# Chained attention: full-partition row gathers and stores, with the carried row reloaded from the partial-sum table in DRAM

A Trainium2 kernel in raw Bass, reviewed for correctness before it was run.

## The reference

~~~python
import numpy as np
import jax
import jax.numpy as jnp
def _softmax(x, axis=-1):
    return jax.nn.softmax(x, axis=axis)
def _gelu(x):
    return jax.nn.gelu(x, approximate=True)
def _silu(x):
    return jax.nn.silu(x)
def _sigmoid(x):
    return jax.nn.sigmoid(x)
def _layernorm(x, axis=-1, eps=1e-05):
    m = jnp.mean(x, axis=axis, keepdims=True)
    v = jnp.var(x, axis=axis, keepdims=True)
    return (x - m) / jnp.sqrt(v + eps)
def _scatter_add(tgt, idx, src, axis=0):
    return tgt.at[idx].add(src)
def _segment_sum(src, seg, n):
    return jax.ops.segment_sum(src, seg, n)
kernel_name = 'mk_gnn_ffn_d1_gnn_r8_027913'
def setup_inputs(seed: int=0):
    np.random.seed(seed)
    _w = jnp.asarray
    def _rec_inputs():
        import jax
        import jax.numpy as jnp
        _gk = jax.random.key(seed)
        x = -0.0003713 + 1 * jax.random.normal(jax.random.fold_in(_gk, 1), (6250, 256), jnp.float32)
        src = jax.random.randint(jax.random.fold_in(_gk, 2), (100000,), 0, 6250, jnp.int32)
        dst = jnp.minimum((6250 * jax.random.uniform(jax.random.fold_in(_gk, 3), (100000,)) ** 2.0).astype(jnp.int32), 49999)
        _o = jnp.argsort(dst, stable=True)
        src = src[_o]
        dst = dst[_o]
        return (x, src, dst)
    x, src, dst = _rec_inputs()
    def _L0_gnn_setup():
        import jax, jax.numpy as jnp
        import numpy as np
        N_NODES = 6250
        N_EDGES = 100000
        IN_FEAT = 256
        OUT_FEAT = 64
        NHEAD = 4
        ALPHA = 0.2
        key = jax.random.key(seed)
        k_x, k_e, k_w, k_al, k_ar = jax.random.split(key, 5)
        x = jax.random.normal(k_x, (N_NODES, IN_FEAT), dtype=jnp.float32)
        edge = jax.random.randint(k_e, (2, N_EDGES), 0, N_NODES, dtype=jnp.int64)
        stdv_w = np.sqrt(6.0 / (IN_FEAT + OUT_FEAT * NHEAD))
        W = jax.random.uniform(k_w, (IN_FEAT, OUT_FEAT * NHEAD), minval=-stdv_w, maxval=stdv_w, dtype=jnp.float32)
        stdv_a = np.sqrt(6.0 / (NHEAD + OUT_FEAT))
        a_l = jax.random.uniform(k_al, (1, NHEAD, OUT_FEAT), minval=-stdv_a, maxval=stdv_a, dtype=jnp.float32)
        a_r = jax.random.uniform(k_ar, (1, NHEAD, OUT_FEAT), minval=-stdv_a, maxval=stdv_a, dtype=jnp.float32)
        return {'x': x, 'edge': edge, 'W': W, 'a_l': a_l, 'a_r': a_r}
    _L0_gnn_all = _L0_gnn_setup()
    _L0_gnn_in = {k: v for k, v in _L0_gnn_all.items() if k in ('W', 'a_l', 'a_r')}
    del _L0_gnn_all
    def _L0_ffn_setup():
        import jax, jax.numpy as jnp
        import numpy as np
        B, N, D = (16, 512, 256)
        NUM_EXPERTS, TOP_K, HEADS = (4, 2, 4)
        N_EDGES = 131072
        LN_EPS = 1e-05
        def _layernorm(x, g, b):
            mu = x.mean(-1, keepdims=True)
            var = ((x - mu) ** 2).mean(-1, keepdims=True)
            return (x - mu) * jax.lax.rsqrt(var + LN_EPS) * g + b
        def _forward(x, edge_index, W_gat, att_src, att_dst, b_gat, ln_gamma, ln_beta, W1, b1, W2, b2):
            Bc, Nc, Dc = x.shape
            M = Bc * Nc
            x_flat = x.reshape(M, Dc)
            h = (x_flat @ W_gat).reshape(M, HEADS, NUM_EXPERTS)
            loops = jnp.arange(M, dtype=edge_index.dtype)
            src = jnp.concatenate([edge_index[0], loops])
            dst = jnp.concatenate([edge_index[1], loops])
            a_src = (h * att_src).sum(-1)
            a_dst = (h * att_dst).sum(-1)
            e = jax.nn.leaky_relu(a_src[src] + a_dst[dst], negative_slope=0.2)
            e_max = jax.ops.segment_max(e, dst, num_segments=M)
            ee = jnp.exp(e - e_max[dst])
            denom = jax.ops.segment_sum(ee, dst, num_segments=M)
            alpha = ee / (denom[dst] + 1e-16)
            msg = h[src] * alpha[:, :, None]
            agg = jax.ops.segment_sum(msg, dst, num_segments=M).reshape(M, HEADS * NUM_EXPERTS) + b_gat
            scores = _layernorm(agg, ln_gamma, ln_beta).reshape(M, HEADS, NUM_EXPERTS).mean(1)
            scores = scores.reshape(Bc, Nc, NUM_EXPERTS)
            topk_s, topk_i = jax.lax.top_k(scores, TOP_K)
            w = jax.nn.softmax(topk_s, axis=-1)
            out = jnp.zeros_like(x)
            for ei in range(NUM_EXPERTS):
                g = jnp.where(topk_i == ei, w, 0.0).sum(-1)
                hh = jax.nn.gelu(x @ W1[ei] + b1[ei], approximate=False)
                out = out + g[..., None] * (hh @ W2[ei] + b2[ei])
            return out
        key = jax.random.key(seed)
        ks = jax.random.split(key, 8)
        s = 0.05
        return {'x': jax.random.normal(ks[0], (B, N, D), jnp.float32), 'W_gat': jax.random.normal(ks[1], (D, HEADS * NUM_EXPERTS), jnp.float32) * s, 'att_src': jax.random.normal(ks[2], (HEADS, NUM_EXPERTS), jnp.float32) * s, 'att_dst': jax.random.normal(ks[3], (HEADS, NUM_EXPERTS), jnp.float32) * s, 'b_gat': jnp.zeros((HEADS * NUM_EXPERTS,), jnp.float32), 'ln_gamma': jnp.ones((HEADS * NUM_EXPERTS,), jnp.float32), 'ln_beta': jnp.zeros((HEADS * NUM_EXPERTS,), jnp.float32), 'W1': jax.random.normal(ks[4], (NUM_EXPERTS, D, 2 * D), jnp.float32) * s, 'b1': jnp.zeros((NUM_EXPERTS, 2 * D), jnp.float32), 'W2': jax.random.normal(ks[5], (NUM_EXPERTS, 2 * D, D), jnp.float32) * s, 'b2': jnp.zeros((NUM_EXPERTS, D), jnp.float32), 'edge_index': jax.random.randint(ks[6], (2, N_EDGES), 0, B * N, jnp.int32)}
    _L0_ffn_all = _L0_ffn_setup()
    _L0_ffn_in = {k: v for k, v in _L0_ffn_all.items() if k in ('W_gat', 'att_src', 'att_dst', 'b_gat', 'ln_gamma', 'ln_beta', 'W1', 'b1', 'W2', 'b2', 'edge_index')}
    del _L0_ffn_all
    return {'x': x, 'src': src, 'dst': dst, 'L0_gnn_W': _L0_gnn_in['W'], 'L0_gnn_a_l': _L0_gnn_in['a_l'], 'L0_gnn_a_r': _L0_gnn_in['a_r'], 'L0_ffn_W_gat': _L0_ffn_in['W_gat'], 'L0_ffn_att_src': _L0_ffn_in['att_src'], 'L0_ffn_att_dst': _L0_ffn_in['att_dst'], 'L0_ffn_b_gat': _L0_ffn_in['b_gat'], 'L0_ffn_ln_gamma': _L0_ffn_in['ln_gamma'], 'L0_ffn_ln_beta': _L0_ffn_in['ln_beta'], 'L0_ffn_W1': _L0_ffn_in['W1'], 'L0_ffn_b1': _L0_ffn_in['b1'], 'L0_ffn_W2': _L0_ffn_in['W2'], 'L0_ffn_b2': _L0_ffn_in['b2'], 'L0_ffn_edge_index': _L0_ffn_in['edge_index']}
def reference(x, src, dst, L0_gnn_W, L0_gnn_a_l, L0_gnn_a_r, L0_ffn_W_gat, L0_ffn_att_src, L0_ffn_att_dst, L0_ffn_b_gat, L0_ffn_ln_gamma, L0_ffn_ln_beta, L0_ffn_W1, L0_ffn_b1, L0_ffn_W2, L0_ffn_b2, L0_ffn_edge_index):
    import jax
    import jax.numpy as jnp
    def _L0_gnn_ref(x, edge, W, a_l, a_r):
        import jax, jax.numpy as jnp
        import numpy as np
        N_NODES = 6250
        N_EDGES = 100000
        IN_FEAT = 256
        OUT_FEAT = 64
        NHEAD = 4
        ALPHA = 0.2
        N = x.shape[0]
        H, F = (a_l.shape[1], a_l.shape[2])
        h = (x @ W).reshape(N, H, F)
        h_l = (a_l * h).sum(-1)
        h_r = (a_r * h).sum(-1)
        row, col = (edge[0], edge[1])
        e = jax.nn.leaky_relu(h_l[row] + h_r[col], ALPHA)
        m = jax.lax.stop_gradient(jax.ops.segment_max(e, row, num_segments=N))
        ex = jnp.exp(e - m[row])
        denom = jax.ops.segment_sum(ex, row, num_segments=N)[row]
        att = ex / jnp.maximum(denom, jnp.asarray(1e-16, ex.dtype))
        msg = att[:, :, None] * h[col]
        out = jax.ops.segment_sum(msg, row, num_segments=N)
        return out.reshape(N, H * F)
    def _L0_ffn_ref(x, W_gat, att_src, att_dst, b_gat, ln_gamma, ln_beta, W1, b1, W2, b2, edge_index):
        import jax, jax.numpy as jnp
        import numpy as np
        B, N, D = (16, 512, 256)
        NUM_EXPERTS, TOP_K, HEADS = (4, 2, 4)
        N_EDGES = 131072
        LN_EPS = 1e-05
        def _layernorm(x, g, b):
            mu = x.mean(-1, keepdims=True)
            var = ((x - mu) ** 2).mean(-1, keepdims=True)
            return (x - mu) * jax.lax.rsqrt(var + LN_EPS) * g + b
        def _forward(x, edge_index, W_gat, att_src, att_dst, b_gat, ln_gamma, ln_beta, W1, b1, W2, b2):
            Bc, Nc, Dc = x.shape
            M = Bc * Nc
            x_flat = x.reshape(M, Dc)
            h = (x_flat @ W_gat).reshape(M, HEADS, NUM_EXPERTS)
            loops = jnp.arange(M, dtype=edge_index.dtype)
            src = jnp.concatenate([edge_index[0], loops])
            dst = jnp.concatenate([edge_index[1], loops])
            a_src = (h * att_src).sum(-1)
            a_dst = (h * att_dst).sum(-1)
            e = jax.nn.leaky_relu(a_src[src] + a_dst[dst], negative_slope=0.2)
            e_max = jax.ops.segment_max(e, dst, num_segments=M)
            ee = jnp.exp(e - e_max[dst])
            denom = jax.ops.segment_sum(ee, dst, num_segments=M)
            alpha = ee / (denom[dst] + 1e-16)
            msg = h[src] * alpha[:, :, None]
            agg = jax.ops.segment_sum(msg, dst, num_segments=M).reshape(M, HEADS * NUM_EXPERTS) + b_gat
            scores = _layernorm(agg, ln_gamma, ln_beta).reshape(M, HEADS, NUM_EXPERTS).mean(1)
            scores = scores.reshape(Bc, Nc, NUM_EXPERTS)
            topk_s, topk_i = jax.lax.top_k(scores, TOP_K)
            w = jax.nn.softmax(topk_s, axis=-1)
            out = jnp.zeros_like(x)
            for ei in range(NUM_EXPERTS):
                g = jnp.where(topk_i == ei, w, 0.0).sum(-1)
                hh = jax.nn.gelu(x @ W1[ei] + b1[ei], approximate=False)
                out = out + g[..., None] * (hh @ W2[ei] + b2[ei])
            return out
        return _forward(x, edge_index, W_gat, att_src, att_dst, b_gat, ln_gamma, ln_beta, W1, b1, W2, b2)
    edge_index = jnp.stack([src, dst])
    x = x + _L0_gnn_ref(_layernorm(x, axis=-1), edge_index, L0_gnn_W, L0_gnn_a_l, L0_gnn_a_r)
    x = x + _L0_ffn_ref(_layernorm(x, axis=-1)[None], L0_ffn_W_gat, L0_ffn_att_src, L0_ffn_att_dst, L0_ffn_b_gat, L0_ffn_ln_gamma, L0_ffn_ln_beta, L0_ffn_W1, L0_ffn_b1, L0_ffn_W2, L0_ffn_b2, L0_ffn_edge_index)[0]
    return x
_drawn_inputs = setup_inputs
def setup_inputs(seed=0):
    import zlib
    import numpy as np
    out = dict(_drawn_inputs(seed))
    spreads = {'L0_ffn_b_gat': (0.0, 0.1),
     'L0_ffn_ln_gamma': (1.0, 0.2),
     'L0_ffn_ln_beta': (0.0, 0.1),
     'L0_ffn_b1': (0.0, 0.1),
     'L0_ffn_b2': (0.0, 0.1)}
    factors = {}
    for name, (base, spread) in spreads.items():
        noise = np.random.default_rng([zlib.crc32(name.encode()), seed]).standard_normal(out[name].shape)
        drawn = base * np.exp(spread * noise) if base else spread * noise
        out[name] = jnp.asarray(drawn.astype(out[name].dtype))
    for name, factor in factors.items():
        out[name] = (out[name] * factor).astype(out[name].dtype)
    return out
~~~

## The kernel before

This version passed the check below.

Parts that the change does not touch are left out, as marked.

~~~python
import numpy as np
from contextlib import ExitStack
import concourse.bass as bass
from concourse import mybir
from concourse.alu_op_type import AluOpType as ALU
F32 = mybir.dt.float32
F16 = mybir.dt.float16
BF16 = mybir.dt.bfloat16
I32 = mybir.dt.int32
ACT = mybir.ActivationFunctionType
AX_X = mybir.AxisListType.X
P = 128
LANE_BITS = 7
HEADS = 4
UNIT2 = 64
BIG = 1e30
SLOPE = 0.2
TINY = 1e-16
EPS = 1e-5
ROW_BITS = 13
COL_BITS = 13
CODE_BASE = 0x3C000000
LAST_CODE = 2.0 - 2.0 ** -10
NOWHERE = 1 << 20
# ... lines 25 to 39 left out
class Semaphores:
    def __init__(self, nc):
        self.nc, self.held = nc, []
    def new(self, name):
        self.held.append(self.nc.alloc_semaphore(name))
# ... lines 45 to 49 left out
SLOT_BITS = 17
SLOTS = 1 << (SLOT_BITS - LANE_BITS)
# ... lines 52 to 55 left out
HOME, TURNED = range(0, SLOT_BITS - LANE_BITS), range(LANE_BITS, SLOT_BITS)
# ... lines 57 to 81 left out
STAGES = SLOT_BITS * (SLOT_BITS + 1) // 2
OPERATIONS = sum(2 if turn is None or whole else 4 for turn, whole, *_ in network())
# ... lines 84 to 118 left out
class Sort:
    def __init__(self, nc, top, q, ctx, tag, edges, key_dram, val_dram, n_nodes, c):
        def sb(name, s, dt=F32):
            return ctx.enter_context(nc.sbuf_tensor(f"{tag}_{name}", s, dt))
# ... lines 123 to 131 left out
        self.psum = ctx.enter_context(nc.psum_tensor(f"{tag}_turned", [P, SLOTS], F32))
# ... lines 133 to 213 left out
class RunIndex:
    def __init__(self, nc, ctx, tag, J, n_tiles):
        def sb(name, s, dt=F32):
            return ctx.enter_context(nc.sbuf_tensor(f"{tag}_{name}", s, dt))
        T = n_tiles
# ... lines 219 to 223 left out
class Runs:
    def __init__(self, nc, top, q, ctx, tag, index, sorted_code, c):
        def sb(name, s, dt=F32):
            return ctx.enter_context(nc.sbuf_tensor(f"{tag}_{name}", s, dt))
        def sem(name):
            return top.new(f"{tag}_{name}")
        def ps(name):
            return ctx.enter_context(nc.psum_tensor(f"{tag}_{name}", [P, 512], F32))
        J, T = index.J, index.T
        self.index, self.J, self.T, self.c, self.sorted = index, J, T, c, sorted_code
        self.relaid = J != SLOTS
        if self.relaid:
            self.code = sb("run_code", [P, J])
            self.flat = nc.dram_tensor(f"{tag}_flat", [P * SLOTS], F32, kind="Internal").ap()
# ... lines 238 to 255 left out
    def vector(self, v):
# ... lines 257 to 271 left out
        B = 8
# ... lines 273 to 329 left out
class Spread:
    def __init__(self, nc, top, q, ctx, tag, runs, own, own_edge, own_table):
        def sb(name, s, dt=F32):
            return ctx.enter_context(nc.sbuf_tensor(f"{tag}_{name}", s, dt))
        def sem(name):
            return top.new(f"{tag}_{name}")
        J = runs.J
        self.runs, self.own, self.own_table, self.J = runs, own, own_table, J
        self.own_edge = own_edge
        self.starts = nc.dram_tensor(f"{tag}_starts", [P * J, HEADS], F32, kind="Internal").ap()
# ... lines 340 to 350 left out
    def gpsimd(self, g):
# ... lines 352 to 359 left out
        g.indirect_dma_start(self.row0[:, :], None, self.own_table,
                             bass.IndirectOffsetOnAxis(ap=runs.row0_idx[:, 0:1], axis=0),
                             bounds_check=T * P - 1, oob_is_err=False).then_inc(self.s_row0, 16)
    def vector(self, v):
        runs = self.runs
# ... lines 365 to 377 left out
class Attend:
    RING = 3
    def __init__(self, nc, top, q, ctx, tag, runs, own_edge, carry, table, D, unit, dve_heads):
        def sb(name, s, dt=F32):
            return ctx.enter_context(nc.sbuf_tensor(f"{tag}_{name}", s, dt))
        def sem(name):
            return top.new(f"{tag}_{name}")
        J, U, W = runs.J, unit, D + 2 * HEADS
# ... lines 386 to 388 left out
        self.sums = nc.dram_tensor(f"{tag}_sums", [P * J, W], F32, kind="Internal").ap()
# ... lines 390 to 398 left out
    def gpsimd(self, g):
        U, TW = self.U, self.D + HEADS
        for u in range(self.units):
            z = u % self.RING
            if u >= self.RING:
                g.wait_ge(self.s_stored[z], 16 * (u // self.RING))
            for k in range(U):
                g.indirect_dma_start(self.ring[z][:, k, 0:TW], None, self.table,
                                     bass.IndirectOffsetOnAxis(ap=self.runs.col[:, u * U + k:u * U + k + 1], axis=0))\
                    .then_inc(self.s_rows[z], 16)
    def sync(self, sp):
        U = self.U
        sums = self.sums.rearrange("(p j) w -> p j w", p=P)
        for u in range(self.units):
            z = u % self.RING
            sp.wait_ge(self.s_scanned, u + 1)
            if self.dve_heads < HEADS:
                sp.wait_ge(self.s_high, u + 1)
            sp.dma_start(sums[:, u * U:(u + 1) * U, :], self.ring[z][:, :, :]).then_inc(self.s_stored[z], 16)
        for z in range(self.RING):
            sp.wait_ge(self.s_stored[z], 16 * len(range(z, self.units, self.RING)))
    def vector(self, v):
        U, D, F, W, runs = self.U, self.D, self.F, self.W, self.runs
# ... lines 422 to 426 left out
        for u in range(self.units):
            rows, z = self.ring[u % self.RING], u % self.RING
            high, prior = self.high[u % 2], self.high[1 - u % 2]
            new = runs.newrun[:, u * U:(u + 1) * U]
            v.wait_ge(self.s_rows[z], 16 * U * (u // self.RING + 1))
            q.step(v.tensor_tensor(self.score[:, :, :], self.own_edge[:, :, u * U:(u + 1) * U],
                                   rows[:, :, D:D + HEADS].rearrange("p u h -> p h u"), ALU.add))
# ... lines 434 to 478 left out
    def scalar(self, a):
        U, D, F = self.U, self.D, self.F
# ... lines 481 to 491 left out
class Collect:
    SPACE = (3 + 4 * HEADS) * P
    def __init__(self, nc, top, q, ctx, tag, runs, att, acc, c, space, psum=None, stored=()):
        def sb(name, s, dt=F32):
            return ctx.enter_context(nc.sbuf_tensor(f"{tag}_{name}", s, dt))
        def sem(name):
            return top.new(f"{tag}_{name}")
        def ps(name):
            return ctx.enter_context(nc.psum_tensor(f"{tag}_{name}", [P, 512], F32))
        self.runs, self.att, self.acc, self.c, self.stored = runs, att, acc, c, stored
        W = att.W
# ... lines 503 to 515 left out
    def gpsimd(self, g):
        runs, att, T = self.runs, self.att, self.runs.T
        limit = att.sums.shape[0] - 1
        for s_stored, value in self.stored:
            g.wait_ge(s_stored, value)
        g.wait_ge(self.s_blank, 1)
        g.indirect_dma_start(self.tail[:, :], None, att.sums,
                             bass.IndirectOffsetOnAxis(ap=runs.fix_idx[:, 0:1], axis=0),
                             bounds_check=limit, oob_is_err=False).then_inc(self.s_tail, 16)
        g.wait_ge(self.s_fixed, 1)
        g.indirect_dma_start(att.sums, bass.IndirectOffsetOnAxis(ap=runs.fix_idx[:, 0:1], axis=0),
                             self.part[:, :], None, bounds_check=limit, oob_is_err=False).then_inc(self.s_put, 16)
        g.wait_ge(self.s_blank, 2)
        g.wait_ge(self.s_put, 16)
        for t in range(T):
            g.indirect_dma_start(self.acc[:, t, :], None, att.sums,
                                 bass.IndirectOffsetOnAxis(ap=runs.end_idx[:, t:t + 1], axis=0),
                                 bounds_check=limit, oob_is_err=False).then_inc(self.s_acc, 16)
        g.wait_ge(self.s_acc, 16 * T)
    def vector(self, v):
# ... lines 536 to 564 left out
        v.sem_inc(self.s_linked, 1)
        v.wait_ge(self.s_tail, 16)
        do(v.tensor_tensor(self.new_top[:, :], self.top[:, :], self.tail[:, D + HEADS:W], ALU.max))
        q.step(v.tensor_tensor(self.two[:, 0, :], self.top[:, :], self.new_top[:, :], ALU.subtract))
# ... lines 569 to 607 left out
def add_attended(nc, tag, x, acc):
    T, D = x.shape[1], x.shape[2]
    F = D // HEADS
    with ExitStack() as ctx:
        recip = ctx.enter_context(nc.sbuf_tensor(f"{tag}_recip", [P, T, HEADS], F32))
        s_v = ctx.enter_context(nc.semaphore(f"{tag}_add"))
# ... lines 614 to 627 left out
class Experts:
    BT = 7
    def __init__(self, nc, ctx, xnT, w1_dram, b1_dram, w2_dram, n_tiles):
        E, DIM, HID = w1_dram.shape
# ... lines 632 to 635 left out
        def sb(name, s, dt=F32):
            return ctx.enter_context(nc.sbuf_tensor(f"ffn_{name}", s, dt))
        def sem(name):
            return ctx.enter_context(nc.semaphore(f"ffn_{name}"))
# ... lines 640 to 642 left out
        self.products = nc.dram_tensor("products", [E, n_tiles * P, DIM], F32, kind="Internal").ap()
        self.psH = [ctx.enter_context(nc.psum_tensor(f"ffn_psH{i}", [P, 2, 512], F32)) for i in range(2)]
        self.psY = [ctx.enter_context(nc.psum_tensor(f"ffn_psY{i}", [P, 512], F32)) for i in range(4)]
        self.s_w, self.s_h, self.s_hid, self.s_y, self.s_prod = sem("w"), sem("h"), sem("hid_made"), sem("y"), sem("prod")
        self.s_kept = [sem("kept0"), sem("kept1")]
    def sync(self, sp):
        E, K = self.E, self.K
# ... lines 650 to 723 left out
class Mix:
    def __init__(self, nc, ctx, c, gate, products, b2_dram, x_dram, out_dram):
# ... lines 726 to 729 left out
        def sb(name, s, dt=F32):
            return ctx.enter_context(nc.sbuf_tensor(f"mix_{name}", s, dt))
        def sem(name):
            return ctx.enter_context(nc.semaphore(f"mix_{name}"))
# ... lines 734 to 737 left out
        self.psG = [ctx.enter_context(nc.psum_tensor(f"mix_psG{i}", [P, 512], F32)) for i in range(2)]
        self.psT = [ctx.enter_context(nc.psum_tensor(f"mix_psT{i}", [P, 512], F32)) for i in range(2)]
# ... lines 740 to 743 left out
    def sync(self, sp):
        B, T, N = self.B, self.T, self.N
# ... lines 746 to 755 left out
    def scalar(self, a):
# ... lines 757 to 761 left out
        B, T, N = self.B, self.T, self.N
# ... lines 763 to 771 left out
    def tensor(self, pe):
        pe.wait_ge(self.s_b2, 16)
        for t in range(self.T + 1):
# ... lines 775 to 778 left out
            if t >= 1:
# ... lines 780 to 782 left out
                pe.matmul(self.psG[(t - 1) % 2][:, 0:self.DIM], self.gateT[:, (t - 1) % 2, :], self.b2[:, :],
                          start=True, stop=True).then_inc(self.s_bias, 1)
    def vector(self, v):
        B, E = self.B, self.E
        v.wait_ge(self.s_in, 16)
        for t in range(self.T):
# ... lines 789 to 793 left out
            for e in range(E):
                v.wait_ge(self.s_v, t * self.PER + e + 1)
                v.scalar_tensor_tensor(out=self.x[:, t, :], in0=self.ring[z][:, t % B, e, :], scalar=self.gate[:, t, e:e + 1],
                                       in1=self.x[:, t, :], op0=ALU.mult, op1=ALU.add).then_inc(self.s_v, 1)
class Histogram:
    def __init__(self, nc, top, q, ctx, tag, code, J, n_tiles, c):
        def sb(name, s, dt=F32):
            return ctx.enter_context(nc.sbuf_tensor(f"{tag}_{name}", s, dt))
        def sem(name):
            return top.new(f"{tag}_{name}")
        def ps(name):
            return ctx.enter_context(nc.psum_tensor(f"{tag}_{name}", [P, 512], F32))
        T = n_tiles
# ... lines 807 to 815 left out
    def vector(self, v):
# ... lines 817 to 829 left out
        B = 8
# ... lines 831 to 863 left out
    def tensor(self, pe):
# ... lines 865 to 874 left out
        pe.wait_ge(self.s_cnt_sb, 1)
        pe.matmul(self.ps_pre[:, 0:T], c["before"][:, :], self.count[:, :], start=True, stop=True)
        pe.matmul(self.ps_pre[:, T:2 * T], c["ones"][:, :], self.count[:, :], start=True, stop=True)\
            .then_inc(self.s_pre, 1)
def divide(q, v, whole, rest, quotient, spare, d):
# ... lines 880 to 887 left out
        do(v.tensor_scalar(rest, rest, 0.0 if step < 0 else float(d), step, op, ALU.mult))
        do(v.tensor_tensor(quotient, quotient, rest, ALU.add))
    do(v.scalar_tensor_tensor(out=rest, in0=quotient, scalar=-float(d), in1=whole, op0=ALU.mult, op1=ALU.add))
LIVE = P - 1
GROUPS = 3
WIDE = 33
CHAINS = GROUPS * WIDE
UNIT_STEPS = 30
class ChainIndex:
    def __init__(self, nc, ctx, tag, edges, n_tiles):
        def sb(name, s, dt=F32):
            return ctx.enter_context(nc.sbuf_tensor(f"{tag}_{name}", s, dt))
        self.steps = -(-edges // (LIVE * CHAINS))
        self.M, self.T, self.chunks = self.steps * LIVE, n_tiles, self.steps * CHAINS
        self.slots = self.M * CHAINS
        self.rows = LIVE * self.chunks
        M, T = self.M, n_tiles
        self.col, self.end_lane = sb("col", [P, self.chunks], I32), sb("end_lane", [P, self.chunks], F16)
        self.newrun, self.endrun = sb("newrun", [WIDE, GROUPS, M], BF16), sb("endrun", [WIDE, GROUPS, M], BF16)
        self.end_idx, self.start_idx = sb("end_idx", [P, T], I32), sb("start_idx", [P, T], I32)
        self.fix_idx, self.row0_idx = sb("fix_idx", [P, 1], I32), sb("row0_idx", [WIDE, GROUPS], I32)
        self.first_row, self.last_row = sb("first_row", [P, 1]), sb("last_row", [P, 1])
class ChainRuns:
    def __init__(self, nc, top, q, ctx, tag, index, sorted_code, c):
        def sb(name, s, dt=F32):
            return ctx.enter_context(nc.sbuf_tensor(f"{tag}_{name}", s, dt))
        def sem(name):
            return top.new(f"{tag}_{name}")
        x = index
        assert x.slots <= P * SLOTS and x.chunks % 2 == 0 and x.chunks // 2 <= 512
        self.index, self.q, self.c, self.sorted = index, q, c, sorted_code
        self.flat = nc.dram_tensor(f"{tag}_flat", [P * SLOTS], F32, kind="Internal").ap()
        J = x.slots // P + 1
        self.J = J
        self.even = sb("even", [P, J])
        self.code, self.by_chain = sb("code_x", [WIDE, GROUPS, x.M]), sb("code_c", [CHAINS, x.M])
        self.itmp, self.rowf = sb("itmp_x", [WIDE, GROUPS * x.M], I32), sb("rowf_x", [WIDE, GROUPS, x.M])
        self.chain_i, self.chain_f = sb("chain_i", [CHAINS, x.M], I32), sb("chain_f", [CHAINS, x.M])
        self.new = sb("new", [WIDE, GROUPS, x.M])
        self.end = sb("end", [WIDE, GROUPS, x.steps, P])
# ... lines 928 to 932 left out
        self.ps = [ctx.enter_context(nc.psum_tensor(f"{tag}_ps_turn{i}", [P, 1024], F32)) for i in range(2)]
        self.s_flat, self.s_place, self.s_x = sem("flat"), sem("place"), sem("x_made")
        self.s_turn = sem("index_turned")
    def sync(self, sp):
# ... lines 937 to 940 left out
        sp.dma_start(self.code[:, :, :], self.flat[0:x.slots].rearrange("(g i m) -> i g m", g=GROUPS, i=WIDE))\
            .then_inc(self.s_flat, 16)
        sp.dma_start(self.by_chain[:, :], self.flat[0:x.slots].rearrange("(p m) -> p m", p=CHAINS))\
            .then_inc(self.s_flat, 16)
    def gpsimd(self, g):
        g.iota(self.place[:, :, :], [[0, self.index.steps], [1, LIVE]], base=0, channel_multiplier=0,
               allow_small_or_imprecise_dtypes=True).then_inc(self.s_place, 1)
    def vector(self, v):
        x, q, c, hist = self.index, self.q, self.c, self.hist
        M, K = x.M, x.steps
        q.eng = v
        def do(ins):
            q.step(ins)
            q.wait()
        def backwards(ap):
            return bass.AP(ap.tensor, ap.offset + M - 1, [list(ap.ap[0]), [-1, M]])
        q.step(v.memset(x.fix_idx[:, :], NOWHERE))
        q.step(v.memset(x.first_row[:, :], -2.0))
        q.step(v.memset(x.last_row[:, :], -1.0))
        v.wait_ge(self.s_flat, 64)
        code = self.code[:, :, :].bitcast(I32).rearrange("p g m -> p (g m)")
        do(v.tensor_scalar(self.itmp[:, :], code, COL_BITS, (1 << ROW_BITS) - 1, ALU.logical_shift_right, ALU.bitwise_and))
        do(v.tensor_copy(self.rowf[:, :, :].rearrange("p g m -> p (g m)"), self.itmp[:, :]))
        q.step(v.memset(self.new[:, :, 0:1], 1.0))
        do(v.tensor_tensor(self.new[:, :, 1:M], self.rowf[:, :, 1:M], self.rowf[:, :, 0:M - 1], ALU.not_equal))
        q.step(v.tensor_scalar(x.newrun[:, :, :], self.new[:, :, :], -BIG, None, ALU.mult))
        q.step(v.tensor_scalar(x.endrun[:, :, 0:M - 1], self.new[:, :, 1:M], -BIG, None, ALU.mult))
        do(v.tensor_scalar(self.itmp[:, :], code, (1 << COL_BITS) - 1, None, ALU.bitwise_and))
        q.step(v.tensor_copy(self.colf[:, :, :].rearrange("p g m -> p (g m)"), self.itmp[:, :]))
        do(v.memset(x.endrun[:, :, :].rearrange("p g (k l) -> p g k l", k=K)[:, :, :, LIVE - 1], -BIG))
        v.wait_ge(self.s_place, 1)
        ends = self.end[:, :, :, :]
        place = self.place[:, :, :].rearrange("p k l -> p (k l)")
        for g in range(GROUPS):
            q.step(v.tensor_tensor_scan(backwards(self.rowf[:, g, :]), backwards(x.endrun[:, g, :]), backwards(place),
# ... lines 976 to 987 left out
        do(v.tensor_copy(self.chain_f[:, :], self.chain_i[:, :]))
        q.step(v.tensor_copy(x.first_row[0:CHAINS, :], self.chain_f[:, 0:1]))
        q.step(v.tensor_copy(x.last_row[0:CHAINS, :], self.chain_f[:, M - 1:M]))
        q.wait()
        do(v.tensor_scalar(self.chain_f[:, :], self.chain_f[:, :], x.first_row[0:CHAINS, 0:1], None, ALU.is_equal))
        whole, rest, quotient, step = [t[0:CHAINS, 0:1] for t in self.div]
        do(v.tensor_reduce(whole, self.chain_f[:, :], AX_X, ALU.add))
        do(v.tensor_scalar(whole, whole, 1.0, None, ALU.subtract))
        divide(q, v, whole, rest, quotient, self.div_i[0:CHAINS, 0:1], LIVE)
        do(v.scalar_tensor_tensor(out=step, in0=rest, scalar=float(x.chunks), in1=c["part_id"][0:CHAINS, :],
                                  op0=ALU.mult, op1=ALU.add))
        do(v.scalar_tensor_tensor(out=step, in0=quotient, scalar=float(CHAINS), in1=step, op0=ALU.mult, op1=ALU.add))
        do(v.tensor_copy(x.fix_idx[0:CHAINS, :], step))
        hist.vector(v)
        v.wait_ge(self.s_turn, 1)
        half = x.chunks // 2
        for i in range(2):
            q.step(v.tensor_copy(x.end_lane[:, i * half:(i + 1) * half], self.ps[0][:, i * 512:i * 512 + half]))
            q.step(v.tensor_copy(x.col[0:LIVE, i * half:(i + 1) * half], self.ps[1][0:LIVE, i * 512:i * 512 + half]))
        hist.starts(v, x.start_idx[:, :])
        hist.last_positions(v)
        whole, quotient, step, lane = [t[:, :] for t in self.div]
        divide(q, v, hist.start[:, :], whole, quotient, self.div_i[:, :], M)
        divide(q, v, whole, lane, step, self.div_i[:, :], LIVE)
        do(v.scalar_tensor_tensor(out=step, in0=step, scalar=float(CHAINS), in1=quotient, op0=ALU.mult, op1=ALU.add))
        do(v.scalar_tensor_tensor(out=step, in0=lane, scalar=float(x.chunks), in1=step, op0=ALU.mult, op1=ALU.add))
        do(v.tensor_tensor(step, step, hist.none[:, :], ALU.add))
        q.step(v.tensor_copy(x.end_idx[:, :], step))
# ... lines 1016 to 1018 left out
    def tensor(self, pe):
        x, ident = self.index, self.c["ident"]
        pe.wait_ge(self.s_x, 1)
        half = x.chunks // 2
        for k in range(x.steps):
            for g in range(GROUPS):
# ... lines 1025 to 1031 left out
class ChainSpread:
    def __init__(self, nc, top, q, ctx, tag, index, own, own_table):
        def sb(name, s, dt=F32):
            return ctx.enter_context(nc.sbuf_tensor(f"{tag}_{name}", s, dt))
# ... lines 1036 to 1039 left out
        self.starts = nc.dram_tensor(f"{tag}_starts", [x.slots, HEADS], F32, kind="Internal").ap()
        self.units = nc.dram_tensor(f"{tag}_own_units", [x.steps, GROUPS, WIDE, HEADS, LIVE], F32, kind="Internal").ap()
# ... lines 1042 to 1060 left out
    def gpsimd(self, g):
        x = self.index
        g.wait_ge(self.s_zero, 16)
        for t in range(x.T):
            g.indirect_dma_start(self.starts, bass.IndirectOffsetOnAxis(ap=x.start_idx[:, t:t + 1], axis=0),
                                 self.own[:, t, :], None, bounds_check=x.slots - 1, oob_is_err=False)\
                .then_inc(self.s_set, 16)
        g.wait_ge(self.s_tab, 16)
        g.wait_ge(self.q.sem, self.before + 2)
        for n in range(GROUPS):
            g.indirect_dma_start(self.row0[:, n, :], None, self.own_table,
                                 bass.IndirectOffsetOnAxis(ap=x.row0_idx[:, n:n + 1], axis=0),
                                 bounds_check=x.T * P - 1, oob_is_err=False).then_inc(self.s_row0, 16)
    def vector(self, v):
        x, q = self.index, self.q
# ... lines 1076 to 1089 left out
class ChainAttend:
    SUB, NSUB = 11, 3
    def __init__(self, nc, top, q, ctx, tag, index, own_units, carry, table, D, c):
        def sb(name, s, dt=F32):
            return ctx.enter_context(nc.sbuf_tensor(f"{tag}_{name}", s, dt))
        def sem(name):
            return top.new(f"{tag}_{name}")
        x, W = index, D + 2 * HEADS
        self.index, self.own_units, self.carry, self.table, self.c, self.q = index, own_units, carry, table, c, q
        self.D, self.W, self.F, self.TW = D, W, D // HEADS, D + HEADS
        assert self.SUB * self.NSUB == WIDE
        self.sums = nc.dram_tensor(f"{tag}_sums", [x.rows, W], F32, kind="Internal").ap()
        self.ring = [sb(f"ring{z}", [P, WIDE, W]) for z in range(GROUPS)]
        self.idx = sb("idx", [P, GROUPS, WIDE], I32)
        self.own = [sb(f"own{z}", [WIDE, HEADS, LIVE]) for z in range(GROUPS)]
        self.score, self.high = sb("score", [WIDE, HEADS, LIVE]), sb("high", [WIDE, HEADS, LIVE])
# ... lines 1106 to 1110 left out
        self.psE = ctx.enter_context(nc.psum_tensor(f"{tag}_psE", [P, HEADS, P], F32))
        self.psW = ctx.enter_context(nc.psum_tensor(f"{tag}_psW", [P, 512], F32))
        self.psS = [ctx.enter_context(nc.psum_tensor(f"{tag}_psS{i}", [P, 2, 512], F32)) for i in range(2)]
        self.pairs = [(a, min(a + 2, self.SUB)) for a in range(0, self.SUB, 2)]
        self.s_rows = [sem(f"rows{z}") for z in range(GROUPS)]
        self.s_stored = [sem(f"stored{z}") for z in range(GROUPS)]
        self.s_tail = [sem(f"tail{z}") for z in range(GROUPS)]
        self.s_own = [sem(f"own{z}") for z in range(GROUPS)]
        self.s_idx, self.s_e, self.s_taken, self.s_drop = sem("idx"), sem("e"), sem("taken"), sem("drop")
        self.s_exp, self.s_back, self.s_turned, self.s_msg = sem("exp"), sem("back"), sem("turned"), sem("msg")
        self.s_sum, self.s_out, self.s_carry, self.s_blank = sem("sum"), sem("out"), sem("carry_in"), sem("blank")
        self.s_pad_pe, self.s_pad_pool = sem("pad_pe"), sem("pad_pool")
    def gpsimd(self, g):
        x = self.index
        g.wait_ge(self.s_blank, 1)
        with g.Fori(0, x.steps) as r:
            for z in range(GROUPS):
                g.tensor_copy(self.idx[0:LIVE, z, :], x.col[0:LIVE, bass.ds(r * CHAINS + z * WIDE, WIDE)])\
                    .then_inc(self.s_idx, 1)
                g.wait_ge(self.s_idx, r * GROUPS + (z + 1))
                g.wait_ge(self.s_stored[z], r * 16 + 16)
                g.wait_ge(self.s_tail[z], r * 16 + 16)
                g.sem_inc(self.s_pad_pool, 1)
                for k in range(WIDE):
                    g.indirect_dma_start(self.ring[z][0:LIVE, k, 0:self.TW], None, self.table,
                                         bass.IndirectOffsetOnAxis(ap=self.idx[0:LIVE, z, k:k + 1], axis=0))\
                        .then_inc(self.s_rows[z], 16)
    def sync(self, sp):
        x, K, TW = self.index, self.index.steps, self.TW
        sums = self.sums.rearrange("(l c) w -> l c w", l=LIVE)
        pairs_per_unit = self.NSUB * len(self.pairs)
        for z in range(GROUPS):
            sp.dma_start(self.own[z][:, :, :], self.own_units[0, z, :, :, :]).then_inc(self.s_own[z], 16)
        def unit(r, z, more):
            sp.wait_ge(self.s_out, r * (GROUPS * (pairs_per_unit + 1)) + ((z + 1) * (pairs_per_unit + 1) + 2))
            sp.dma_start(sums[:, bass.ds(r * CHAINS + z * WIDE, WIDE), :], self.ring[z][0:LIVE, :, :])\
                .then_inc(self.s_stored[z], 16)
            sp.dma_start(self.ring[z][LIVE:P, :, 0:TW], self.ring[z][LIVE - 1:LIVE, :, 0:TW]).then_inc(self.s_tail[z], 16)
            if more:
                sp.dma_start(self.own[z][:, :, :], self.own_units[bass.ds(r + 1, 1), z, :, :, :]
                             .rearrange("o i h l -> (o i) h l")).then_inc(self.s_own[z], 16)
        with sp.Fori(0, K - 1) as r:
            for z in range(GROUPS):
                unit(r, z, True)
        for z in range(GROUPS):
            unit(K - 1, z, False)
        for z in range(GROUPS):
            sp.wait_ge(self.s_stored[z], 16 * (K + 1))
            sp.wait_ge(self.s_tail[z], 16 * (K + 1))
        last = (LIVE - 1) * x.chunks + (K - 1) * CHAINS
        sp.dma_start(self.carry[0:CHAINS, :], self.sums[last:last + CHAINS, :]).then_inc(self.s_carry, 16)
        sp.wait_ge(self.s_carry, 16)
    def tensor(self, pe):
        x, D, TW, ident = self.index, self.D, self.TW, self.c["ident"]
        NP = len(self.pairs)
        per = self.NSUB * NP
        pe.sem_inc(self.s_sum, per)
        with pe.Fori(0, x.steps) as r:
            for z in range(GROUPS):
                rows = self.ring[z]
                pe.wait_ge(self.s_rows[z], r * (16 * WIDE) + 16 * WIDE)
                pe.wait_ge(self.s_taken, r * GROUPS + (z + 1))
                pe.sem_inc(self.s_pad_pe, 1)
                for h in range(HEADS):
# ... lines 1175 to 1182 left out
                for b in range(self.NSUB):
                    pe.wait_ge(self.s_msg, r * (GROUPS * self.NSUB) + (z * self.NSUB + b + 1))
                    for n, (lo, hi) in enumerate(self.pairs):
                        at = (z * self.NSUB + b) * NP + n
                        pe.wait_ge(self.s_out, r * (GROUPS * (per + 1)) + (at + 2 + (at - 2) // per))
                        for k in range(lo, hi):
                            last = pe.matmul(self.psS[at % 2][:, k - lo, 0:TW], self.hot[:, b, k, :],
                                             rows[:, b * self.SUB + k, 0:TW], start=True, stop=True)
                        last.then_inc(self.s_sum, 1)
    def scalar(self, a):
        x, D, TW, W = self.index, self.D, self.TW, self.W
        NP = len(self.pairs)
        per = self.NSUB * NP
        a.sem_inc(self.s_out, 2)
        a.sem_inc(self.s_turned, 1)
        with a.Fori(0, x.steps) as r:
            for z in range(GROUPS):
                rows = self.ring[z]
                a.wait_ge(self.s_drop, r * GROUPS + (z + 1))
                a.activation(self.both[:, 0:HEADS, :], self.drop[:, :, :], ACT.Exp).then_inc(self.s_exp, 1)
# ... lines 1203 to 1205 left out
                a.wait_ge(self.s_turned, r * GROUPS + (z + 2))
                a.activation(rows[:, :, TW:W], self.turned[z][:, HEADS:2 * HEADS, :].rearrange("p h u -> p u h"), ACT.Copy)\
                    .then_inc(self.s_out, 1)
                for b in range(self.NSUB):
                    for n, (lo, hi) in enumerate(self.pairs):
                        at = (z * self.NSUB + b) * NP + n
                        a.wait_ge(self.s_sum, r * (GROUPS * per) + (at + 1 + per))
                        a.activation(rows[:, b * self.SUB + lo:b * self.SUB + hi, 0:TW],
                                     self.psS[at % 2][:, 0:hi - lo, 0:TW], ACT.Copy).then_inc(self.s_out, 1)
    def vector(self, v):
        x, D, F, TW, c = self.index, self.D, self.F, self.TW, self.c
        NP, SUB = len(self.pairs), self.SUB
        q = self.q
        q.eng = v
        for z in range(GROUPS):
            v.sem_inc(self.s_stored[z], 16)
            v.sem_inc(self.s_tail[z], 16)
            q.step(v.memset(self.ring[z][96:P, :, :], 0.0))
        q.step(v.memset(self.held[:, :, :], -BIG))
        q.step(v.memset(self.carry[:, :], 0.0))
# ... lines 1226 to 1228 left out
        v.sem_inc(self.s_taken, 1)
        def backwards(ap):
            return bass.AP(ap.tensor, ap.offset + LIVE - 1, [list(ap.ap[0]), [-1, LIVE]])
        with v.Fori(0, x.steps) as r:
            q.enter(r, GROUPS * UNIT_STEPS)
            for z in range(GROUPS):
                rows, u, done = self.ring[z], r * GROUPS + z, q.n
                new = x.newrun[:, z, bass.ds(r * LIVE, LIVE)]
                v.wait_ge(self.s_own[z], r * 16 + 16)
                v.wait_ge(self.s_e, r * GROUPS + (z + 1))
                v.tensor_tensor(self.score[:, :, :], self.own[z][:, :, :], self.psE[0:WIDE, :, 0:LIVE], ALU.add)\
                    .then_inc(self.s_taken, 1)
                q.step(v.tensor_copy(self.ends[:, :], x.endrun[:, z, bass.ds(r * LIVE, LIVE)]))
                v.wait_ge(self.s_taken, r * GROUPS + (z + 2))
                q.step(v.scalar_tensor_tensor(out=self.score[:, :, :], in0=self.score[:, :, :], scalar=SLOPE,
                                              in1=self.score[:, :, :], op0=ALU.mult, op1=ALU.max))
                q.step(v.memset(rows[0:LIVE, :, D:TW], 1.0))
                q.wait()
                for h in range(HEADS):
# ... lines 1248 to 1263 left out
                for b in range(self.NSUB):
                    v.wait_ge(self.s_sum, r * (GROUPS * self.NSUB * NP) + (z * self.NSUB + b + 1) * NP)
                    q.step(v.tensor_tensor(self.hot[:, b, :, :],
                                           x.end_lane[:, bass.ds(r * CHAINS + (z * WIDE + b * SUB), SUB)].unsqueeze(2)
                                           .to_broadcast([P, SUB, P]),
                                           c["iota16"][:, :].unsqueeze(1).to_broadcast([P, SUB, P]), ALU.is_equal))
                v.wait_ge(self.s_turned, r * GROUPS + (z + 2))
                v.wait_ge(self.s_tail[z], r * 16 + 16)
                for b in range(self.NSUB):
                    for lo, hi in ((0, 4), (4, 8), (8, SUB)):
# ... lines 1274 to 1277 left out
                    lo, hi = b * SUB, (b + 1) * SUB
                    q.step(v.tensor_tensor(rows[:, lo:hi, D:TW], rows[:, lo:hi, D:TW],
                                           self.turned[z][:, 0:HEADS, lo:hi].rearrange("p h u -> p u h"), ALU.mult))
                    q.wait()
                    v.sem_inc(self.s_msg, 1)
                assert q.n - done == UNIT_STEPS, q.n - done
            q.leave(x.steps)
def reuse(r, i, ring, unroll):
    last = i - ring if i >= ring else max(k for k in range(unroll) if k % ring == i % ring) - unroll
    return r * unroll + (last + 1 + unroll)
def make_constants(nc, ctx):
    def sb(name, s, dt=F32):
        return ctx.enter_context(nc.sbuf_tensor(f"const_{name}", s, dt))
    c = {"iota16": sb("iota16", [P, P], F16), "part_id": sb("part_id", [P, 1]), "ones": sb("ones", [P, P]),
         "before": sb("before", [P, P]), "after": sb("after", [P, P]), "ident": sb("ident", [P, P])}
    s_made = ctx.enter_context(nc.semaphore("constants_made"))
# ... lines 1294 to 1308 left out
def load_x(nc, ctx, x_dram, x, n_tiles, tag):
    N = x_dram.shape[0]
    full = N // P
    s_zero = ctx.enter_context(nc.semaphore(f"{tag}_x_zero"))
    s_x = ctx.enter_context(nc.semaphore(f"{tag}_x_loaded"))
# ... lines 1314 to 1325 left out
def norm_project(nc, tag, c, x, n_tiles, w_dram, own_dram, far_dram, xnT, table, own, acc):
    D = w_dram.shape[1]
    F = D // HEADS
    TW = D + HEADS
    K = x.shape[2] // P
    DIM = x.shape[2]
    U = 7
    assert n_tiles % U == 0
    with ExitStack() as ctx:
        def sb(name, s, dt=F32):
            return ctx.enter_context(nc.sbuf_tensor(f"{tag}_{name}", s, dt))
        def sem(name):
            return ctx.enter_context(nc.semaphore(f"{tag}_{name}"))
# ... lines 1339 to 1351 left out
        psT = [ctx.enter_context(nc.psum_tensor(f"{tag}_psT{i}", [P, 512], F32)) for i in range(2)]
        psH = [ctx.enter_context(nc.psum_tensor(f"{tag}_psH{i}", [P, 512], F32)) for i in range(2)]
# ... lines 1354 to 1359 left out
        def _(sp):
# ... lines 1361 to 1363 left out
            with sp.Fori(0, n_tiles // U) as r:
                for i in range(U):
                    sp.wait_ge(s_ht, r * U + (i + 1))
                    sp.dma_start(table[bass.ds((r * U + i) * P, P), :], ht[:, i, 0:TW]).then_inc(s_tab[i], 16)
            for i in range(U):
                sp.wait_ge(s_tab[i], 16 * (n_tiles // U) + 16)
        @block.vector
        def _(v):
# ... lines 1372 to 1402 left out
            def normalise(r, i):
                t = r * U + i
                v.wait_ge(s_pt, reuse(r, i, 2, U))
                v.tensor_scalar(xn[:, i % 2, :], x[:, bass.ds(t, 1), :].rearrange("p o d -> p (o d)"), mean[:, bass.ds(t, 1)],
                                rstd[:, bass.ds(t, 1)], ALU.subtract, ALU.mult).then_inc(s_xn, 1)
            def keep(r, i):
                t = r * U + i
# ... lines 1410 to 1423 left out
        def _(a):
# ... lines 1425 to 1429 left out
            with a.Fori(0, n_tiles // U) as r:
# ... lines 1431 to 1438 left out
                def projected(i):
                    a.wait_ge(s_ph, r * U + (i + 1 + U))
                    a.wait_ge(s_tab[i], r * 16 + 16)
                    a.wait_ge(s_own, r * U + (i + 1))
                    a.activation(ht[:, i, :], psH[i % 2][:, 0:TW + HEADS], ACT.Copy).then_inc(s_ht, 1)
                transposed(0)
                for i in range(U):
# ... lines 1446 to 1473 left out
def make_gates(nc, acc, self_rows, own, bias_dram, gamma_dram, beta_dram, gate):
    T = acc.shape[1]
    E = gate.shape[2]
    W = HEADS * E
    with ExitStack() as ctx:
        def sb(name, s, dt=F32):
            return ctx.enter_context(nc.sbuf_tensor(f"gate_{name}", s, dt))
# ... lines 1481 to 1495 left out
        s_drop, s_self = [ctx.enter_context(nc.semaphore(f"gate_s{n}")) for n in ("drop", "self")]
        s_load, s_v, s_var, s_std, s_top, s_exp = [ctx.enter_context(nc.semaphore(f"gate_s{n}"))
# ... lines 1498 to 1577 left out
def gnn_moe_kernel(nc, x_dram, src, dst, W, a_l, a_r, W_gat, att_src, att_dst, b_gat, ln_gamma, ln_beta, W1, b1, W2,
                   b2, edge_index, out_dram):
    N, DIM = x_dram.shape
    T = -(-N // P)
# ... lines 1582 to 1585 left out
    table1 = nc.dram_tensor("table1", [T * P, TW1], F32, kind="Internal").ap()
    table2 = nc.dram_tensor("table2", [T * P, TW2], F32, kind="Internal").ap()
    own_table1 = nc.dram_tensor("own_table1", [T * P, HEADS], F32, kind="Internal").ap()
    own_table2 = nc.dram_tensor("own_table2", [T * P, HEADS], F32, kind="Internal").ap()
    with ExitStack() as ctx:
        def sb(name, s, dt=F32, where=ctx):
            return where.enter_context(nc.sbuf_tensor(name, s, dt))
        c = make_constants(nc, ctx)
        q = Steps(None, ctx.enter_context(nc.semaphore("vector_steps")))
# ... lines 1595 to 1622 left out
        with ExitStack() as first:
# ... lines 1624 to 1647 left out
            x1 = nc.dram_tensor("x_mid", [T * P, DIM], F32, kind="Internal").ap()
# ... lines 1649 to 1651 left out
            s_mid = first.enter_context(nc.semaphore("mid"))
# ... lines 1653 to 1716 left out
def kernel(**inputs):
# ... lines 1718 to 1725 left out
    for name in names:
# ... lines 1727 to 1730 left out
        args.append(nc.dram_tensor(f"in_{name}", a.shape, mybir.dt.from_np(a.dtype), kind="ExternalInput").ap())
    out = nc.dram_tensor("out_x", arrays["in_x"].shape, F32, kind="ExternalOutput").ap()
# ... lines 1733 to 1735 left out
~~~

## The change

Each unit of `ChainAttend` works on 127 live lanes plus one lane that carries the previous step's last row. The version makes the gathers and the partial-sum stores span all 128 partitions, so that these DMAs spread over all the DMA engines instead of using an awkward 127-partition shape. Lane 127 is gathered from table row 0 as filler. From the second step on, the sync engine then overwrites it with lane 126 of the previous step, read back from `sums`, and the first step is peeled because nothing is carried into it.

~~~diff
--- before.py
+++ after.py
@@ -899,9 +899,9 @@
             return ctx.enter_context(nc.sbuf_tensor(f"{tag}_{name}", s, dt))
         self.steps = -(-edges // (LIVE * CHAINS))
         self.M, self.T, self.chunks = self.steps * LIVE, n_tiles, self.steps * CHAINS
         self.slots = self.M * CHAINS
-        self.rows = LIVE * self.chunks
+        self.rows = P * self.chunks
         M, T = self.M, n_tiles
         self.col, self.end_lane = sb("col", [P, self.chunks], I32), sb("end_lane", [P, self.chunks], F16)
         self.newrun, self.endrun = sb("newrun", [WIDE, GROUPS, M], BF16), sb("endrun", [WIDE, GROUPS, M], BF16)
         self.end_idx, self.start_idx = sb("end_idx", [P, T], I32), sb("start_idx", [P, T], I32)
@@ -956,8 +956,9 @@
             return bass.AP(ap.tensor, ap.offset + M - 1, [list(ap.ap[0]), [-1, M]])
         q.step(v.memset(x.fix_idx[:, :], NOWHERE))
         q.step(v.memset(x.first_row[:, :], -2.0))
         q.step(v.memset(x.last_row[:, :], -1.0))
+        q.step(v.memset(x.col[96:P, :], 0))
         v.wait_ge(self.s_flat, 64)
         code = self.code[:, :, :].bitcast(I32).rearrange("p g m -> p (g m)")
         do(v.tensor_scalar(self.itmp[:, :], code, COL_BITS, (1 << ROW_BITS) - 1, ALU.logical_shift_right, ALU.bitwise_and))
         do(v.tensor_copy(self.rowf[:, :, :].rearrange("p g m -> p (g m)"), self.itmp[:, :]))
@@ -1124,40 +1125,46 @@
         x = self.index
         g.wait_ge(self.s_blank, 1)
         with g.Fori(0, x.steps) as r:
             for z in range(GROUPS):
-                g.tensor_copy(self.idx[0:LIVE, z, :], x.col[0:LIVE, bass.ds(r * CHAINS + z * WIDE, WIDE)])\
+                g.tensor_copy(self.idx[:, z, :], x.col[:, bass.ds(r * CHAINS + z * WIDE, WIDE)])\
                     .then_inc(self.s_idx, 1)
                 g.wait_ge(self.s_idx, r * GROUPS + (z + 1))
                 g.wait_ge(self.s_stored[z], r * 16 + 16)
-                g.wait_ge(self.s_tail[z], r * 16 + 16)
                 g.sem_inc(self.s_pad_pool, 1)
                 for k in range(WIDE):
-                    g.indirect_dma_start(self.ring[z][0:LIVE, k, 0:self.TW], None, self.table,
-                                         bass.IndirectOffsetOnAxis(ap=self.idx[0:LIVE, z, k:k + 1], axis=0))\
+                    g.indirect_dma_start(self.ring[z][:, k, 0:self.TW], None, self.table,
+                                         bass.IndirectOffsetOnAxis(ap=self.idx[:, z, k:k + 1], axis=0))\
                         .then_inc(self.s_rows[z], 16)
     def sync(self, sp):
         x, K, TW = self.index, self.index.steps, self.TW
-        sums = self.sums.rearrange("(l c) w -> l c w", l=LIVE)
+        sums = self.sums.rearrange("(l c) w -> l c w", l=P)
         pairs_per_unit = self.NSUB * len(self.pairs)
         for z in range(GROUPS):
             sp.dma_start(self.own[z][:, :, :], self.own_units[0, z, :, :, :]).then_inc(self.s_own[z], 16)
-        def unit(r, z, more):
+        def unit(r, z, first, more):
+            if not first:
+                sp.wait_ge(self.s_rows[z], r * (16 * WIDE) + 16 * WIDE)
+                sp.wait_ge(self.s_stored[z], r * 16 + 16)
+                sp.dma_start(self.ring[z][LIVE:P, :, 0:TW],
+                             sums[LIVE - 1:LIVE, bass.ds(r * CHAINS + (z * WIDE - CHAINS), WIDE), 0:TW])\
+                    .then_inc(self.s_tail[z], 16)
             sp.wait_ge(self.s_out, r * (GROUPS * (pairs_per_unit + 1)) + ((z + 1) * (pairs_per_unit + 1) + 2))
-            sp.dma_start(sums[:, bass.ds(r * CHAINS + z * WIDE, WIDE), :], self.ring[z][0:LIVE, :, :])\
+            sp.dma_start(sums[:, bass.ds(r * CHAINS + z * WIDE, WIDE), :], self.ring[z][:, :, :])\
                 .then_inc(self.s_stored[z], 16)
-            sp.dma_start(self.ring[z][LIVE:P, :, 0:TW], self.ring[z][LIVE - 1:LIVE, :, 0:TW]).then_inc(self.s_tail[z], 16)
             if more:
                 sp.dma_start(self.own[z][:, :, :], self.own_units[bass.ds(r + 1, 1), z, :, :, :]
                              .rearrange("o i h l -> (o i) h l")).then_inc(self.s_own[z], 16)
-        with sp.Fori(0, K - 1) as r:
+        for z in range(GROUPS):
+            unit(0, z, True, True)
+        with sp.Fori(1, K - 1) as r:
             for z in range(GROUPS):
-                unit(r, z, True)
+                unit(r, z, False, True)
         for z in range(GROUPS):
-            unit(K - 1, z, False)
+            unit(K - 1, z, False, False)
         for z in range(GROUPS):
             sp.wait_ge(self.s_stored[z], 16 * (K + 1))
-            sp.wait_ge(self.s_tail[z], 16 * (K + 1))
+            sp.wait_ge(self.s_tail[z], 16 * K)
         last = (LIVE - 1) * x.chunks + (K - 1) * CHAINS
         sp.dma_start(self.carry[0:CHAINS, :], self.sums[last:last + CHAINS, :]).then_inc(self.s_carry, 16)
         sp.wait_ge(self.s_carry, 16)
     def tensor(self, pe):
~~~

## The check

The check is the build for the chip, then a run in the instruction-level simulator with its race detector on. The run must end, and the outputs must be finite and agree with the reference within bounds. The ways it can end:

A. it passes
B. a data race: two accesses to the same memory (SBUF, PSUM or DRAM) that nothing orders, a PSUM bank conflict among them
C. a semaphore race: a wait that different increments can meet, or an increment or clear that is not ordered with a wait and can change what the wait sees
D. deadlock or hang: instructions wait on each other for ever, whether the build finds the cycle, the simulator stops, or the run times out
E. NaN or inf turns up in an output or on the way
F. wrong values: finite, but they differ from the reference by more than the check allows
G. a read of memory that was never written or still holds another tile's data, or an access out of bounds
H. the build refuses the kernel: no space, an operand or instruction that the hardware rules do not allow, or a check of the builder such as low-precision accumulation
I. the chip stops the program with an error

## The review, before the run

**Ring lane 127, columns 0:TW (highest risk).** The writers within a trip are now the gather, the tail DMA, the vector multiply and the scalar copy.
- Gather before tail: `sp.wait_ge(self.s_rows[z], r * (16 * WIDE) + 16 * WIDE)` waits for all 33 gathers, 528 counts per trip.
- Tail before multiply: the vector engine still has `v.wait_ge(self.s_tail[z], r * 16 + 16)` ahead of the row products. `memset(rows[0:LIVE, :, D:TW], 1.0)` leaves lane 127 alone.
- Scalar's early `rows[:, :, TW:W]` write touches other columns.
- The main PE matmuls follow `s_msg`, hence the tail.

**PE score transposes: the place of least trust.** They run after `s_rows` and before any `s_tail` wait. Previously Pool's `s_tail` wait put the tail ahead of `s_rows`; now the tail may be in flight while PE reads. If the elided lines read `rows[0:LIVE, :, D + h]` there is no overlap. If they read all 128 partitions, this is a race on lane 127, columns D:TW. The consumer takes only `self.psE[0:WIDE, :, 0:LIVE]`, and the memset is also confined to the live lanes. The existing `s_tail` wait sits just before the products, as if those were lane 127's first reader. That favours the safe form without proving it.

**Removed Pool wait.** The next gather waits for `s_stored[z]`. That store follows `s_out`, which follows scalar, PE, `s_msg` and the vector engine's `s_tail` wait. Tail(r) is therefore ordered before gather(r+1) through the chain.

**Counts.**
- `s_tail`: the initial 16 plus K−1 tails gives 16K, matching the final wait. Trip 0 needs 16; trip r needs 16+16r, which is its own tail.
- `s_stored`: 16 plus K stores gives 16(K+1). The new wait at trip r asks for 16+16r, so stores 0..r−1 have landed before `sums` is read.
- `s_own`: one initial load plus reloads in trips 0..K−2 gives K loads. Peeling changes nothing.
- 100000 edges over 127·99 gives K=8, so the middle loop `Fori(1, K - 1)` runs six trips.

**Deadlock.** Vector unit (r,z) now needs a tail that sync issues only after storing unit (r,z−1). Every engine takes units in the same order, and no engine needs (r,z) to finish (r,z−1). Gather(r,z) needs only store(r−1,z). This costs overlap but makes no cycle.

**DRAM `sums`.** `x.rows` becomes 128·792 = 101376, and the lane stride stays `chunks`. `end_idx`, `fix_idx` and `last` therefore keep their meaning. `NOWHERE` = 1048576 is still above the `Collect` limit. The tail reads columns (r−1)·99+z·33, disjoint from the store at r·99+z·33. The offset has a negative constant, but r≥1 keeps it non-negative. Source and destination are both [1, 33, TW].

**Uninitialised data.** `x.col[96:P]` is zeroed before `tensor_copy` fills 0:LIVE, with many `do` waits between, so lane 127 keeps index 0. The `idx` copy and gather cover all partitions. Before each 128-partition store, scalar has written lane 127 in both column ranges.

**Step 0 numerics.** Lane 127 used to be zero and now holds finite table row 0. Its weight must vanish. `held` starts at −BIG and `newrun` is −BIG at position 0, so the carry's exponential should be 0, and 0 times finite is 0. The exact `drop` formula is elided, which leaves a small risk of wrong values.

**Steps counter.** The extra `q.step` lies outside the `UNIT_STEPS` loop. `before + 2` in `ChainSpread` appears to be taken from the running count.

**Build.** Partition start 96 with 32 rows is the form already used for `ring`. Two register-valued waits before one DMA and a loop starting at 1 are mild novelties on the sync queue.

Chances: A 68%, B 18%, C 2%, D 2%, E 1%, F 4%, G 1%, H 4%, I 0%.

Forecast: A.

## The result

The version failed with a data race.

~~~text
RaceCondition: Single-core race (core 0)
WRITE(at1_idx) without proper synchronization with prior op READ(at1_idx) that updates at1_rows0 to 16, but this WRITE only waited on at1_rows0 >= 0.
Prior Instruction I-5543 :  PL DMACopy out=[dt.float32@at1_ring0_set:[[8712, 128], [1, 260]]] in=[dt.float32@table1_set:[[260, 6272], [1, 260]], dt.int32@at1_idx_set:[[99, 128], [1, 1]], R[Pool_last_index_5541]] queue=qPoolDynamic mode=Copy oob_is_err=True cce_op=AluOpType.bypass single_packet=False ant_dge_precooked=False  update:S[at1_rows0]+=16
Current Instruction I-5523 :  PL TensorCopy out=[dt.int32@at1_idx_set:[[99, 128], [1, 33]]] in=[dt.int32@e1_col_set:R[Pool_tmp_5528][[792, 128], [1, 33]]]  update:S[at1_idx]++1
~~~

## The repair

A later version passed the same check. Against the failing version:

~~~diff
--- before.py
+++ after.py
@@ -1120,22 +1120,23 @@
         self.s_idx, self.s_e, self.s_taken, self.s_drop = sem("idx"), sem("e"), sem("taken"), sem("drop")
         self.s_exp, self.s_back, self.s_turned, self.s_msg = sem("exp"), sem("back"), sem("turned"), sem("msg")
         self.s_sum, self.s_out, self.s_carry, self.s_blank = sem("sum"), sem("out"), sem("carry_in"), sem("blank")
         self.s_pad_pe, self.s_pad_pool = sem("pad_pe"), sem("pad_pool")
     def gpsimd(self, g):
         x = self.index
         g.wait_ge(self.s_blank, 1)
         with g.Fori(0, x.steps) as r:
             for z in range(GROUPS):
+                g.wait_ge(self.s_stored[z], r * 16 + 16)
+                g.sem_inc(self.s_pad_pool, 1)
                 g.tensor_copy(self.idx[:, z, :], x.col[:, bass.ds(r * CHAINS + z * WIDE, WIDE)])\
                     .then_inc(self.s_idx, 1)
                 g.wait_ge(self.s_idx, r * GROUPS + (z + 1))
-                g.wait_ge(self.s_stored[z], r * 16 + 16)
                 g.sem_inc(self.s_pad_pool, 1)
                 for k in range(WIDE):
                     g.indirect_dma_start(self.ring[z][:, k, 0:self.TW], None, self.table,
                                          bass.IndirectOffsetOnAxis(ap=self.idx[:, z, k:k + 1], axis=0))\
                         .then_inc(self.s_rows[z], 16)
     def sync(self, sp):
         x, K, TW = self.index, self.index.steps, self.TW
         sums = self.sums.rearrange("(l c) w -> l c w", l=P)
         pairs_per_unit = self.NSUB * len(self.pairs)
~~~

## Which parts matter

Each of these was run through the same check:

- only the part of the repair at lines 1129 to 1129 (from `g.tensor_copy(self.idx[:, z, :], x.col[:, bass.ds(r * CHAINS + z * WID`) of the failing version: passed the check
- only the part of the repair at lines 1132 to 1132 (from `g.wait_ge(self.s_stored[z], r * 16 + 16)`) of the failing version: failed with a data race, as before

## Why

The fault is the reuse of `self.idx`. In `ChainAttend.gpsimd` each unit z first overwrites its index slice with `g.tensor_copy(self.idx[:, z, :], x.col[:, bass.ds(r * CHAINS + z * WIDE, WIDE)])`. Only after that copy does it run `g.wait_ge(self.s_stored[z], r * 16 + 16)`. The 33 gathers that follow read the slice as `ap=self.idx[:, z, k:k + 1]` and signal completion on `s_rows[z]`. The slice has one copy per z, so each trip overwrites what the previous trip's gathers read.

The message can be counted out. `at1_rows0` is `s_rows[0]`. The gather that takes it to 16 is the first increment, so it is k=0 of unit z=0 in trip 0.

The flagged write had waited on `at1_rows0 >= 0`, so nothing about that semaphore was known to Pool. That fits the z=0 copy of trip 1:
- By then Pool had waited for `s_idx` up to 3, which its own copies raise.
- It had also waited for each `s_stored[z]` at 16, which is met by the initial `v.sem_inc(self.s_stored[z], 16)`. Neither wait says that a gather has finished.
- By trip 2 Pool would have waited for `s_stored[0]` at 32, which implies the trip-0 gathers.

The same gap exists for z=1 and z=2.

The hunk before line 1129 puts `g.wait_ge(self.s_stored[z], r * 16 + 16)` and a `sem_inc` on `s_pad_pool` ahead of the copy. Run alone, that hunk passed. In trip 1, z=0, the wait asks for 32, which is the initial 16 plus the trip-0 store.
- That store follows `sp.wait_ge(self.s_out, ...)` at 21. This value is 2 primed counts, one early scalar write and 18 pair copies.
- The pair copies follow PE matmuls, and PE had passed `pe.wait_ge(self.s_rows[z], r * (16 * WIDE) + 16 * WIDE)`, which is 528.

So all 33 gathers have completed before the overwrite. This is real ordering, not a silenced check.

Deleting the old wait at line 1132 has nothing to do with the cure. Alone it failed with the same race. With the new wait in place it asks for the same value again. The added `sem_inc` was not tried apart from the wait. Nothing shown waits on `s_pad_pool`, so by the code it orders nothing here.

One thing is not settled. The version before the change also copied into `idx` before its waits, and it passed. Two changes on Pool may bear on this: the copy and gathers grew from 127 to 128 partitions, and `g.wait_ge(self.s_tail[z], r * 16 + 16)` was dropped. In trip 0 that wait was met by the vector engine's initial increment, so by the code it did not cover the trip-0 gathers. The ordering gap looks older than the change. Whether the wider shape or the dropped wait brought it to light was not run.

## On a chip

Nothing shown settles it. Harm would mean one trip's gathers fetching table rows by the next trip's indices, if a gather can still read `idx` after Pool has gone on. The skill's GPSIMD Engine Reference says a pair of Q7 cores generates the descriptors and that consecutive Pool instructions are not a barrier between cores, but it does not say when an indirect DMA reads its indices; if that happens in Pool order, the intervening `s_idx` waits would probably already protect the data.

## The review in hindsight

The gap lies next to the step "**Removed Pool wait.** The next gather waits for `s_stored[z]`." That holds for the gather, but the copy into `idx` is also part of the reuse, and it stands above that wait. The review argued the ring safe from one trip to the next and did not ask whether the same wait stood before everything Pool writes in the unit.

`idx` appears only under uninitialised data: "The `idx` copy and gather cover all partitions." It was never listed as a buffer with a writer, a reader and an order between them, although the changed lines touch both accesses. Writing that row would have shown it. The reader is an asynchronous DMA that signals `s_rows[z]`, the writer is the next trip's copy, and no wait for the previous trip's count of `s_rows[z]`, or for anything downstream of that count, stands before the copy.

The earlier version had the same order and passed, which made it easy to treat as proven. The 18% given to a race came with one named suspect, lane 127 of the ring in the PE transposes. The repaired version kept those accesses and passed, so that suspicion was not the fault.

## What to carry to other kernels

List the index tile of an indirect DMA as a buffer of its own: treat the gather as reading it until its completion semaphore says otherwise, and look for a wait, ahead of the instruction that refills the indices, whose count implies that the gathers of the old indices have completed. Check whether the wait that guards the gather's destination does this, in its place and in its count. Compare the position of the wait with the first write of the unit, not only with the DMA. A passing earlier version with the same order does not show that the order is sound: here it passed, and the same sequence on a wider shape, with one wait fewer, was reported as a race.
